# A change to a kernel

A Trainium2 kernel in raw Bass. Each change is traced through the code before it is run; then its result is given, and at the end why.

## The inputs

From the reference program:

~~~python
kernel_name = 'mk_decoder_preln_d4_seqx_r4_610c40'
~~~

The reference program's inputs, by name, type and shape:

~~~text
x: float32 [8, 256, 256]
ctx_1024: float32 [8, 256, 256]
mask_Bx1xSxS2_ik0: int32 [8, 1, 256, 256]
mask_Bx1xS2_ik0: int32 [8, 1, 256]
mask_BxS2_bk1: bool [8, 256]
L0_attn_in_proj_w: float32 [4864, 256]
L0_attn_in_proj_b: float32 [4864]
L0_attn_conv_w: float32 [2304, 4]
L0_attn_dt_bias: float32 [32]
L0_attn_A_log: float32 [32]
L0_attn_L: float32 [32, 15]
L0_attn_D: float32 [32]
L0_attn_norm_w: float32 [2048]
L0_attn_out_proj_w: float32 [256, 2048]
L0_attn_out_proj_b: float32 [256]
L0_xattn_Wq: float32 [256, 256]
L0_xattn_bq: float32 [256]
L0_xattn_Wk: float32 [256, 256]
L0_xattn_bk: float32 [256]
L0_xattn_Wv: float32 [256, 256]
L0_xattn_bv: float32 [256]
L0_xattn_Wo: float32 [256, 256]
L0_xattn_bo: float32 [256]
L0_ffn_gate_w: float32 [8, 256]
L0_ffn_gate_b: float32 [8]
L0_ffn_w1: float32 [8, 256, 256]
L0_ffn_b1: float32 [8, 256]
L0_ffn_w3: float32 [8, 256, 256]
L0_ffn_b3: float32 [8, 256]
L0_ffn_w2: float32 [8, 256, 256]
L0_ffn_b2: float32 [8, 256]
L0_ffn_ws1: float32 [512, 256]
L0_ffn_bs1: float32 [512]
L0_ffn_ws3: float32 [512, 256]
L0_ffn_bs3: float32 [512]
L0_ffn_ws2: float32 [256, 512]
L0_ffn_bs2: float32 [256]
L1_attn_Wq: float32 [256, 256]
L1_attn_Wk: float32 [256, 256]
L1_attn_Wv: float32 [256, 256]
L1_attn_Wo: float32 [256, 256]
L1_attn_bo: float32 [256]
L1_attn_w: float32 [16]
L1_attn_v: float32 [16]
L1_xattn_Wv: float32 [256, 256]
L1_xattn_Wk: float32 [256, 256]
L1_xattn_Wq: float32 [256, 256]
L1_xattn_Wo: float32 [256, 256]
L1_xattn_bo: float32 [256]
L1_ffn_w_gate: float32 [768, 256]
L1_ffn_w_up: float32 [768, 256]
L1_ffn_w_down: float32 [256, 768]
L2_attn_A: float32 [64]
L2_attn_B: float32 [64, 256]
L2_attn_C: float32 [256, 64]
L2_attn_D: float32 [256]
L2_attn_log_dt: float32 [256]
L2_ffn_switch_w: float32 [256, 8]
L2_ffn_switch_b: float32 [8]
L2_ffn_w1: float32 [8, 256, 1024]
L2_ffn_b1: float32 [8, 1024]
L2_ffn_w2: float32 [8, 1024, 256]
L2_ffn_b2: float32 [8, 256]
L3_attn_Wq: float32 [256, 256]
L3_attn_bq: float32 [256]
L3_attn_Wk: float32 [256, 256]
L3_attn_bk: float32 [256]
L3_attn_Wv: float32 [256, 256]
L3_attn_bv: float32 [256]
L3_attn_gamma: float32 [256]
L3_attn_beta: float32 [256]
L3_xattn_Wq: float32 [256, 512]
L3_xattn_Wkv: float32 [256, 1024]
L3_xattn_Wo: float32 [512, 256]
L3_xattn_ln_x_g: float32 [256]
L3_xattn_ln_x_b: float32 [256]
L3_xattn_ln_l_g: float32 [256]
L3_xattn_ln_l_b: float32 [256]
L3_xattn_ln_o_g: float32 [256]
L3_xattn_ln_o_b: float32 [256]
L3_ffn_gate_w: float32 [8, 256]
L3_ffn_we_gate: float32 [8, 256, 256]
L3_ffn_we_up: float32 [8, 256, 256]
L3_ffn_we_down: float32 [8, 256, 256]
L3_ffn_ws_gate: float32 [512, 256]
L3_ffn_ws_up: float32 [512, 256]
L3_ffn_ws_down: float32 [256, 512]
~~~

## The kernel

This version passes the check below. Parts that the changes do not touch are left out, as marked.

~~~python
from contextlib import ExitStack
import numpy as np
import concourse.bass as bass
from concourse import mybir
P = 128
B, T, D = 8, 256, 256
N = B * T
NT = N // P
KD = D // P
TB = T // P
BLK = 512
NBLK = N // BLK
# ... lines 13 to 35 left out
class Ring:
    def __init__(self, sig, name, bufs):
        self.filled, self.emptied, self.bufs = sig(name + "_filled"), sig(name + "_emptied"), bufs
        self.n_in = self.n_out = 0
    def claim(self, eng):
        if self.n_in >= len(self.bufs):
            eng.wait_ge(self.emptied, self.n_in - len(self.bufs) + 1)
        self.n_in += 1
        return self.bufs[(self.n_in - 1) % len(self.bufs)]
    def fill(self, ins):
        ins.then_inc(self.filled, 1)
    def take(self, eng):
        self.n_out += 1
        eng.wait_ge(self.filled, self.n_out)
        return self.bufs[(self.n_out - 1) % len(self.bufs)]
    def empty(self, ins):
        ins.then_inc(self.emptied, 1)
# ... lines 53 to 55 left out
    def link(self, ins):
        self.n += 1
        ins.then_inc(self.sem, 1)
        self.eng.wait_ge(self.sem, self.n)
# ... lines 60 to 68 left out
        self.banks = [ctx.enter_context(nc.psum_tensor(f"bank{i}", [P, BLK], F32)) for i in range(8)]
# ... lines 70 to 72 left out
        nc, sig = self.nc, Signals(self.nc, tag)
        with nc.Block() as block:
            @block.sync
            def _(sp):
                for dst, src in pairs[0::2]:
                    sp.dma_start(dst, src).then_inc(sig("loaded_sp"), 16)
                sp.wait_ge(sig("loaded_sp"), 16 * len(pairs[0::2]))
            @block.scalar
            def _(act):
                for dst, src in pairs[1::2]:
                    act.dma_start(dst, src).then_inc(sig("loaded_act"), 16)
                if len(pairs) > 1:
                    act.wait_ge(sig("loaded_act"), 16 * len(pairs[1::2]))
# ... lines 86 to 89 left out
    sig = Signals(nc, tag)
# ... lines 91 to 93 left out
        def _(pe):
            for n in range(NBLK):
                for k in range(KD):
                    bank = ring.claim(pe)
                    for j in range(4):
                        last = nc.tensor.transpose(bank[:, j * P:(j + 1) * P], src[:, 4 * n + j, k * P:(k + 1) * P], c.ident[:])
                    ring.fill(last)
        @block.scalar
        def _(act):
            for n in range(NBLK):
                for k in range(KD):
                    bank = ring.take(act)
                    ring.empty(nc.scalar.activation(dstT[:, k, n * BLK:(n + 1) * BLK], bank[:], ACT.Copy))
# ... lines 107 to 110 left out
    sig = Signals(nc, tag)
# ... lines 112 to 142 left out
            def _(pe):
                if dstT is not None:
                    for n in range(NBLK):
                        pe.wait_ge(sig("normed"), n + 1)
                        for k in range(KD):
                            bank = c.banks[2 * n + k]
                            for j in range(4):
                                last = nc.tensor.transpose(bank[:, j * P:(j + 1) * P], rows_of(n)[:, j, k * P:(k + 1) * P], c.ident[:])
                            last.then_inc(sig("transposed"), 1)
# ... lines 152 to 166 left out
def mixture(c, tag, n_routed, n_shared, M, gated, top, biases, renorm=False, capacity=None, parts=1):
    nc = c.nc
    E = n_routed * parts + n_shared
    R = n_routed
# ... lines 171 to 173 left out
    with ExitStack() as stack:
# ... lines 175 to 180 left out
        with ExitStack() as inner:
# ... lines 182 to 196 left out
            tmp = sc("tmp", [P, NT, R])
# ... lines 198 to 204 left out
            with nc.Block() as block:
# ... lines 206 to 232 left out
                def _(pool):
                    for n in range(NBLK):
                        pool.wait_ge(sig("xh"), n + 1)
                        cols = slice(n * BLK, (n + 1) * BLK)
                        nc.gpsimd.tensor_tensor(xl[:, :, cols], c.xT[:, :, cols], xh[:, :, cols].bitcast(F32), ALU.subtract)
                @block.scalar
                def _(act):
                    for n in range(NBLK):
                        cols = slice(n * BLK, (n + 1) * BLK)
                        nc.scalar.activation(xh[:, :, cols], c.xT[:, :, cols], ACT.Copy).then_inc(sig("xh"), 1)
                    act.wait_ge(sig("centred"), 1)
                    nc.scalar.activation(prob[:], prob[:], ACT.Exp).then_inc(sig("exp"), 1)
                    if biases:
                        act.wait_ge(sig("combT"), 1)
                        for i in range(4):
                            nc.scalar.activation(combT[:, 4 * i:4 * i + 4, :].rearrange("e t p -> e (t p)"),
                                                 c.banks[3 + i][0:E, :], ACT.Copy)
                @block.vector
                def _(dve):
# ... lines 252 to 284 left out
                    if capacity:
                        v.tensor_copy(tmp[:], assigned[:]).then_inc(sig("assigned"), 1)
# ... lines 287 to 309 left out
        silu = [sb(f"silu{i}", [P, BLK]) for i in range(2)] if gated else None
# ... lines 311 to 325 left out
                def _(pe):
                    for t in range(NT):
                        ring.fill(nc.tensor.matmul(ring.claim(pe)[:, 0:D], combT[:, t, :], down_b[:], start=True, stop=True))
                @block.vector
                def _(dve):
                    for t in range(NT):
                        bank = ring.take(dve)
                        ring.empty(nc.vector.tensor_tensor(c.x[:, t, :], bank[:, 0:D], c.x[:, t, :], ALU.add))
            sig.clear()
            sig.close()
        sig = Signals(nc, tag + "_w0")
        with nc.Block() as block:
            @block.sync
            def _(sp):
                fetch(sp, 0, 0, sig("raw0"))
                fetch(sp, 1, 1, sig("raw1"))
                sp.wait_ge(sig("raw1"), 16 * n_kinds)
            @block.gpsimd
            def _(pool):
                pool.wait_ge(sig("raw0"), 16 * n_kinds)
                split(pool, 0, sig("wh0"), sig("split0"))
        sig.clear()
        sig.close()
        sig = Signals(nc, tag + "_ex")
        steps = [(i, n) for i in range(2) for n in range(NBLK)]
        passes = ((0, 0), (0, 1), (1, 0))
        def turn(pair, more):
            with nc.Block() as block:
# ... lines 354 to 357 left out
                def _(sp):
                    if more:
                        fetch(sp, 0, pair * 2 + 2, sig("raw0"))
                        sp.wait_ge(sig("split1"), 1)
                        fetch(sp, 1, pair * 2 + 3, sig("raw1"))
                        sp.wait_ge(sig("raw1"), 16 * n_kinds)
# ... lines 364 to 398 left out
                def _(act):
                    if biases:
                        act.wait_ge(sig("b2"), 1)
                    for s, (i, n) in enumerate(steps):
                        for m in range(M):
                            q = s * M + m
                            if q >= 2:
                                act.wait_ge(lin_ring.emptied if gated else sig("hl"), q - 1)
# ... lines 407 to 410 left out
                def _(pool):
                    for s in range(len(steps)):
# ... lines 413 to 419 left out
                        if s == NBLK + 1 and more:
                            pool.wait_ge(sig("raw0"), 16 * n_kinds)
                            pool.wait_ge(out_ring.filled, 2 * NBLK)
                            split(pool, 0, sig("wh0"), sig("split0"))
                @block.vector
                def _(dve):
# ... lines 426 to 430 left out
                    def high(s):
                        i, n = steps[s]
                        for m in range(M):
                            q = s * M + m
                            if gated:
                                dve.wait_ge(up_ring.emptied, q + 1)
# ... lines 437 to 442 left out
                                dve.wait_ge(lin_ring.emptied, q + 1)
                            else:
                                dve.wait_ge(up_ring.emptied, q + 1)
                            if s >= 2 and m == 0:
                                dve.wait_ge(out_ring.filled, 2 * (s - 1))
                            nc.vector.tensor_copy(hh[s % 2][:, m, :], h[q % 2][:]).then_inc(sig("hh"), 1)
                    def add_out(s):
                        i, n = steps[s]
                        for half in range(2):
                            bank = out_ring.take(dve)
                            if s and half == 0:
                                dve.wait_ge(out_ring.emptied, 2 * s)
# ... lines 455 to 479 left out
def out_tail(c, sig, ring, C, heads_out, cT, wo, out_bank):
    KC = C // P
    def on_tensor(pe, evacuated):
# ... lines 483 to 488 left out
        for t in range(TB):
            pe.wait_ge(ring.emptied, evacuated + t + 1)
# ... lines 491 to 500 left out
def softmax_attention(c, tag, H, rows, MQ, KT, DV, kind, scale):
    nc, w = c.nc, c.dram
    NK, C = KT * P, H * DV
# ... lines 504 to 506 left out
    with ExitStack() as stack:
# ... lines 508 to 521 left out
        if not plain:
            wq, wk = sb("wq", [P, KD, MQ * P]), sb("wk", [P, KD, MQ * P])
            wv, wo = sb("wv", [P, KD, C]), sb("wo", [P, C // P, D])
# ... lines 525 to 566 left out
                def _(act):
                    nc.scalar.activation(ev[:], vh[:], ACT.Exp).then_inc(sig("exped"), 1)
                    act.wait_ge(sig("minus_wr"), 1)
                    for h in range(H):
                        nc.scalar.activation(rhat[:, h, :], rhat[:, h, :], ACT.Exp,
                                             bias=vh[:, h:h + 1]).then_inc(sig("exped"), 1)
            sig.clear()
            sig.close()
        sig = Signals(nc, tag)
        with nc.Fori(0, B // ROWS) as turn:
            with nc.Block() as block:
# ... lines 578 to 589 left out
                KC = C // P
# ... lines 591 to 611 left out
                def _(sp):
                    for r in range(ROWS if kind != "decay" else 0):
                        if r >= 2:
                            sp.wait_ge(sig("bias"), r - 1)
                        if kind == "pairs":
                            sp.dma_start(mask[r % 2][:], w["mask_pairs"][row_of(r)]).then_inc(sig(f"mask{r % 2}"), 16)
                        if kind == "plain":
                            sp.dma_start(mask[r % 2][:, 0, :], w["mask_keys"][row_of(r)].to_broadcast([P, NK])).then_inc(sig(f"mask{r % 2}"), 16)
                        if kind == "latent":
                            sp.dma_start(mask[r % 2][:, 0, :], w["mask_bool"][row_of(r)].to_broadcast([P, T])).then_inc(sig(f"mask{r % 2}"), 16)
                @block.tensor
                def _(pe):
# ... lines 624 to 651 left out
                    def attend(r):
# ... lines 653 to 655 left out
                        else:
                            pe.wait_ge(t_ring.emptied, t_at["project", r] + q_banks)
                            pe.wait_ge(s_ring.emptied, s_at["project", r] + k_banks)
                        for i in range(n + 3):
# ... lines 660 to 675 left out
                            if i >= 3:
# ... lines 677 to 680 left out
                                pe.wait_ge(t_ring.emptied, t_at["attend", r] + j + 1)
# ... lines 682 to 686 left out
                    def output(r):
# ... lines 688 to 697 left out
                        for t in range(TB):
                            pe.wait_ge(t_ring.emptied, t_at["output", r] + t + 1)
# ... lines 700 to 706 left out
                def _(act):
                    def project(r):
                        nc.scalar.activation(xb[r % 2][:], c.xT[:, :, bass.ts(row_of(r), T)], ACT.Copy).then_inc(sig("sliced_x"), 1)
                        if plain:
                            nc.scalar.activation(v[r % 2][:], c.ctx[:, bass.ts(row_of(r), TB), :], ACT.Copy).then_inc(sig("sliced_v"), 1)
# ... lines 712 to 718 left out
                    def attend(r):
                        for i in range(n + 1):
                            if i < n:
                                t, h = items[i]
                                nk, g = keys(t), r * n + i
                                act.wait_ge(s_ring.emptied, s_at["attend", r] + i + 1)
# ... lines 725 to 746 left out
                def _(dve):
                    ch = Chain(dve, sig("dve_chain"))
                    vec = nc.vector
                    def project(r):
# ... lines 751 to 755 left out
                        if kind == "pairs":
                            ch.link(vec.tensor_scalar(b_[:], m_[:], 0.0, -1.0, ALU.not_equal, ALU.add))
                            vec.tensor_scalar(b_[:], b_[:], 1e20 * scale, None, ALU.mult).then_inc(sig("bias"), 1)
# ... lines 759 to 789 left out
                    def output(r):
# ... lines 791 to 793 left out
                        for t in range(TB):
                            dve.wait_ge(sig("weighted"), r * n + H * (t + 1))
                            ch.link(vec.reciprocal(rs[:, t, :], rs[:, t, :]))
                            vec.tensor_tensor(heads_out[:, t, :].rearrange("p (h d) -> p h d", h=H),
                                              acc[t][:, 0:C].rearrange("p (h d) -> p h d", h=H),
                                              rs[:, t, :].unsqueeze(2).to_broadcast([P, H, DV]), ALU.mult).then_inc(sig("heads_out"), 1)
# ... lines 800 to 853 left out
def layer1_ffn(c):
# ... lines 855 to 859 left out
    with ExitStack() as stack:
# ... lines 861 to 864 left out
        def scale_of(ch, vec, t, factor=None):
# ... lines 866 to 874 left out
        def quantise(ch, vec, a, t, low=True):
# ... lines 876 to 910 left out
                def _(pool):
                    pool.wait_ge(sig("x_max"), 1)
                    nc.gpsimd.partition_all_reduce(s["x"][:, 0:1], s["x"][:, 0:1], P, bass.bass_isa.ReduceOp.max).then_inc(sig("x_all"), 1)
# ... lines 914 to 926 left out
                def _(act):
                    for n in order:
                        outer, inner_ = (MI, KD) if n != "down" else (KD, MI)
                        for i in range(inner_):
                            for o0 in range(0, outer, 4):
                                bank = ring.take(act)
                                cnt = min(4, outer - o0) * P
                                ring.empty(nc.scalar.activation(wT[n][:, i, o0 * P:o0 * P + cnt], bank[:, 0:cnt], ACT.Copy))
            sig.clear()
            sig.close()
        sig = Signals(nc, "L1f_u")
# ... lines 938 to 942 left out
                def _(pe):
                    for m in range(MI):
                        for n, ring in (("up", u_ring), ("gate", g_ring)):
                            bank = ring.claim(pe)
                            for k in range(KD):
                                last = nc.tensor.matmul(bank[:], wT[n][:, k, m * P:(m + 1) * P], c.xT[:, k, bass.ts(t, BLK)],
                                                        start=(k == 0), stop=(k == KD - 1))
                            ring.fill(last)
                @block.scalar
                def _(act):
                    for m in range(MI):
                        bank = u_ring.take(act)
                        u_ring.empty(nc.scalar.activation(up[:, m, bass.ts(t, BLK)], bank[:], ACT.Copy, scale=s["x"][:, 1:2]))
                @block.vector
                def _(dve):
                    for m in range(MI):
                        bank = g_ring.take(dve)
                        g_ring.empty(nc.vector.tensor_scalar(gate[:, m, bass.ts(t, BLK)], bank[:], s["x"][:, 1:2], None, ALU.mult))
            sig.clear()
        sig.close()
        with ExitStack() as inner:
# ... lines 964 to 967 left out
            with nc.Block() as block:
# ... lines 969 to 1036 left out
                def _(act):
                    for m in range(MI):
                        act.wait_ge(sig("gate_q"), m + 1)
                        if m >= 2:
                            act.wait_ge(sig("weighed"), m - 1)
                        nc.scalar.activation(sg[m % 2][:], gate[:, m, :], ACT.Sigmoid, scale=s["gate"][:, 1:2]).then_inc(sig("sigmoid"), 1)
            sig.clear()
            sig.close()
        sig = Signals(nc, "L1f_d")
# ... lines 1046 to 1048 left out
            def _(pe):
                for t in range(0, NT, 2):
                    bank = ring.claim(pe)
                    for j in range(2):
                        for m in range(MI):
                            last = nc.tensor.matmul(bank[:, j * D:(j + 1) * D], gate[:, m, (t + j) * P:(t + j + 1) * P], wT["down"][:, m, :],
                                                    start=(m == 0), stop=(m == MI - 1))
                    ring.fill(last)
            @block.vector
            def _(dve):
                for t in range(0, NT, 2):
                    bank = ring.take(dve)
                    xs = c.x[:, t:t + 2, :].rearrange("p t d -> p (t d)")
                    ring.empty(nc.vector.scalar_tensor_tensor(out=xs, in0=bank[:], scalar=s["out"][:, 1:2], in1=xs,
                                                              op0=ALU.mult, op1=ALU.add))
        sig.clear()
        sig.close()
def layer2_attn(c):
# ... lines 1067 to 1074 left out
    with ExitStack() as stack:
# ... lines 1076 to 1078 left out
        with ExitStack() as inner:
# ... lines 1080 to 1088 left out
            with nc.Block() as block:
                @block.gpsimd
                def _(pool):
                    nc.gpsimd.memset(u[:], 0.0).then_inc(sig("zeroed"), 1)
                @block.tensor
                def _(pe):
                    for k in range(KD):
                        last = nc.tensor.matmul(c.banks[0][:, 0:S], ones[:], cm[:, k, :], start=(k == 0), stop=(k == KD - 1))
                    last.then_inc(sig("c_sum"), 1)
                @block.vector
                def _(dve):
                    ch = Chain(dve, sig("dve_chain"))
                    vec = nc.vector
                    vec.tensor_tensor(la[:], power[:].unsqueeze(2).to_broadcast([P, L, S]),
                                      am[:].unsqueeze(1).to_broadcast([P, L, S]), ALU.mult).then_inc(sig("exponents"), 1)
# ... lines 1104 to 1111 left out
                def _(act):
                    nc.scalar.activation(ldt[:], ldt[:], ACT.Exp).then_inc(sig("dt"), 1)
                    act.wait_ge(sig("dt"), 1)
                    act.wait_ge(sig("exponents"), 1)
                    for k in range(KD):
                        nc.scalar.activation(ex[k][:], la[:], ACT.Exp, scale=ldt[:, k:k + 1]).then_inc(sig("powers"), 1)
                    act.wait_ge(sig("zeroed"), 1)
                    for k in range(KD):
                        nc.scalar.activation(u[:, k, :, PAD:PAD + T], c.xT[:, k, :].rearrange("p (b t) -> p b t", b=B), ACT.Copy)
# ... lines 1121 to 1124 left out
        sig = Signals(nc, "L2a")
        with nc.Block() as block:
# ... lines 1127 to 1129 left out
            def _(act):
                for k in range(KD):
                    for i, l in enumerate(ON_TENSOR):
                        nc.scalar.activation(diag[:, k, i, :], c.ident[:], ACT.Copy, scale=taps[:, k, l:l + 1]).then_inc(sig("diagonal"), 1)
            @block.tensor
            def _(pe):
# ... lines 1136 to 1144 left out
                for t in range(0, NT, 2):
                    bank = c.banks[t // 2]
                    for j in range(2):
                        for k in range(KD):
                            tt = t + j
# ... lines 1150 to 1175 left out
def layer3_attn(c):
    nc, w = c.nc, c.dram
    H, DH = 16, 16
    with ExitStack() as stack:
# ... lines 1180 to 1182 left out
        wqk, wv = sb("wqk", [P, KD, 2 * D]), sb("wv", [P, KD, D])
# ... lines 1184 to 1187 left out
        qk, rot, tmp = sb("qk", [P, TB, 2, D]), sb("rot", [P, TB, 2, D]), sb("tmp", [P, TB, 2, D])
# ... lines 1189 to 1199 left out
        sig = Signals(nc, "L3a")
        with nc.Fori(0, B) as b:
            with nc.Block() as block:
                qk_bank, v_bank, sum_bank, kv_bank, turn_bank, out_bank = c.banks[0:2], c.banks[2], c.banks[3], c.banks[4], c.banks[5], c.banks[6]
                @block.scalar
                def _(act):
                    nc.scalar.activation(xb[:], c.xT[:, :, bass.ts(b, T)], ACT.Copy).then_inc(sig("sliced"), 1)
                    for t in range(TB):
                        act.wait_ge(sig("biased"), t + 1)
                        nc.scalar.activation(qk[:, t], qk[:, t], ACT.Gelu).then_inc(sig("gelu"), 1)
                    act.wait_ge(sig("turned"), 1)
                    nc.scalar.activation(qrT[:], turn_bank[:].rearrange("p (k t) -> p k t", k=KD), ACT.Copy).then_inc(sig("q_feat"), 1)
                    act.wait_ge(sig("var_eps"), 1)
                    nc.scalar.activation(rstd[:, :, 1], rstd[:, :, 0], ACT.Sqrt).then_inc(sig("std"), 1)
# ... lines 1214 to 1247 left out
                def _(dve):
                    ch = Chain(dve, sig("dve_chain"))
                    vec = nc.vector
                    for t in range(TB):
                        dve.wait_ge(sig("qk"), t + 1)
                        vec.tensor_tensor(qk[:, t].rearrange("p a d -> p (a d)"), qk_bank[t][:], bqk[:], ALU.add).then_inc(sig("biased"), 1)
# ... lines 1254 to 1265 left out
                    vec.tensor_tensor(rot[:], rot[:], tmp[:], ALU.add).then_inc(sig("rotated"), 1)
# ... lines 1267 to 1275 left out
                    vec.tensor_tensor(kv[:], kv_bank[:, 0:T].rearrange("p (m e) -> p m e", m=KD),
                                      diag[:].unsqueeze(1).to_broadcast([P, KD, P]), ALU.mult).then_inc(sig("kv_heads"), 1)
# ... lines 1278 to 1302 left out
def layer0_xattn(c):
    nc, w = c.nc, c.dram
    H, DH, MQ = 16, 16, 4
    normalise(c, "n0x", c.x, dstT=c.xT)
    with ExitStack() as stack:
# ... lines 1308 to 1325 left out
        sig = Signals(nc, "L0x")
        with nc.Fori(0, B) as b:
            with nc.Block() as block:
# ... lines 1329 to 1333 left out
                def _(pe):
# ... lines 1335 to 1349 left out
                    for i in range(H + 2):
# ... lines 1351 to 1361 left out
                        if i >= 2:
                            h = i - 2
                            hs = slice(h * DH, (h + 1) * DH)
                            pe.wait_ge(s_ring.emptied, h + 1)
# ... lines 1366 to 1369 left out
                            nc.tensor.matmul(acc_bank[:, late], a[:, 2 * P:3 * P], ft[:, 1, 1, hs], start=False, stop=True).then_inc(sig("weighted"), 1)
                    tail_pe(pe, 0)
                @block.scalar
                def _(act):
                    nc.scalar.activation(src[0][:], c.xT[:, :, bass.ts(b, T)], ACT.Copy).then_inc(sig("sliced"), 1)
                    act.wait_ge(sig("negative"), 1)
                    nc.scalar.activation(eT[:], eT[:], ACT.Exp).then_inc(sig("exp"), 1)
                    act.wait_ge(sig("negative"), 2)
                    nc.scalar.activation(et[:], et[:], ACT.Exp).then_inc(sig("exp"), 1)
                    tail_act(act)
# ... lines 1380 to 1426 left out
def layer0_attn(c):
    nc, w = c.nc, c.dram
    H, HD, DI, KC = 32, 64, 2048, 4
    MH = H * 16 // P
    MX = 18
    NG, GC = 4, BLK
    normalise(c, "n0a", c.x, dstT=c.xT)
    xt = c.ctxT[:].rearrange("p k n -> p (k n)").rearrange("p (t e) -> p t e", t=TB)
    v = c.ctx[:].rearrange("p a d -> p (a d)").rearrange("p (t e) -> p t e", t=TB)
    yzT = c.ctx[:].rearrange("p a d -> p (a d)").rearrange("p (k t) -> p k t", t=T)
    with ExitStack() as stack:
# ... lines 1438 to 1441 left out
        conv = sb("conv", [P, MX, KC])
        lcol, nega, dtb = sb("lcol", [P, MH]), sb("nega", [P, MH]), sb("dtb", [P, MH])
        dh, bo = sb("dh", [P, H]), sb("bo", [P, D])
# ... lines 1445 to 1456 left out
        xc = [sb(f"xc{i}", [P, 2, KC - 1 + T]) for i in range(3)]
        xf = [sb(f"xf{i}", [P, 2, T]) for i in range(3)]
        bc = sb("bc", [P, 2, T])
        pre, sp, ex1 = sb("pre", [P, 2, MH, T]), sb("sp", [P, 2, MH, T]), sb("soft", [P, 2, MH, T])
        gcT, g, R = sb("gcT", [P, MH, T]), ex1[:, 0], ex1[:, 1]
        dt, gc, lam0, lam8 = (sb(n, [P, TB, H]) for n in ("dt", "gc", "lam0", "lam8"))
        ngc, coef = sb("ngc", [P, TB, H]), sb("coef", [P, TB, H])
        sfac, tfac = sb("sfac", [P, H]), sb("tfac", [P, H])
        qkd, qko, qdiag = sb("qkd", [P, TB, P]), sb("qko", [P, P]), sb("qdiag", [P, TB])
        wv = sb("wv", [P, DI])
# ... lines 1467 to 1472 left out
        tmp, y = spare[:, 0:GC], spare[:, GC:2 * GC].rearrange("p (t d) -> p t d", t=TB)
        zb = [spare[:, 2 * GC:3 * GC], spare[:, 3 * GC:4 * GC]]
        ss = sb("ss", [P, TB, 4])
        sig = Signals(nc, "L0a_c")
        with nc.Block() as block:
            @block.scalar
            def _(act):
                nc.scalar.activation(nega[:], nega[:], ACT.Exp).then_inc(sig("a"), 1)
# ... lines 1481 to 1492 left out
                    vec.tensor_scalar(wout[:, k, :], wout[:, k, :], norm[:, k:k + 1], None, ALU.mult)
        sig.clear()
        sig.close()
        sig = Signals(nc, "L0a")
        with nc.Fori(0, B) as b:
# ... lines 1498 to 1504 stand in the diff
                @block.tensor
                def _(pe):
                    mm, tp = nc.tensor.matmul, nc.tensor.transpose
                    def project(p):
                        bank = ra.claim(pe)
                        for j in range(2):
                            for k in range(KD):
                                last = mm(bank[:, j * T:(j + 1) * T], wx[:, k, (2 * p + j) * P:(2 * p + j + 1) * P], xb[:, k, :],
                                          start=(k == 0), stop=(k == KD - 1))
# ... lines 1514 to 1524 stand in the diff
                            bank = ra.claim(pe)
                            for j in range(2):
                                for k in range(KD):
                                    last = mm(bank[:, j * T:(j + 1) * T], wd[:, i, k, (m + j) * P:(m + j + 1) * P], xb[:, k, :],
                                              start=(k == 0), stop=(k == KD - 1))
                            ra.fill(last)
                    for p in range(3):
                        project(p)
                    pe.wait_ge(sig("silu"), 1)
                    mm(qk_bank[:, 0:T], bc[:, 0, 0:P], bc[:, 1, :], start=True, stop=True)
                    mm(qk_bank[:, T:T + P], bc[:, 0, P:T], bc[:, 1, P:T], start=True, stop=True).then_inc(sig("qk"), 1)
                    for n, a in enumerate((sp[:, 1], sp[:, 0], gcT)):
                        pe.wait_ge(sig("rows"), (1, 1, 2)[n])
# ... lines 1538 to 1545 left out
                    pe.wait_ge(sig("gc_tok"), 1)
                    mm(off_bank[:, 0:H], last_row[:], gc[:, 0, :], start=True, stop=True).then_inc(sig("total"), 1)
                    turn(NPX - 2)
                    turn(NPX - 1)
                    pe.wait_ge(sig("R"), 1)
                    for i in range(NPH + 2):
# ... lines 1552 to 1557 left out
                        if 1 <= i <= NPH:
                            bank = ra.claim(pe)
                            pe.wait_ge(sig("ru"), i)
                            mm(bank[:], vm[:], ru[(i - 1) % 2][:].rearrange("p j t -> p (j t)"), start=True, stop=False)
                            ra.fill(mm(bank[:].rearrange("p (j t) -> p j t", t=P), ident16[:],
                                       never16[:].unsqueeze(1).to_broadcast([P, 4, P]), start=False, stop=True))
                        if i >= 2:
                            q = i - 2
                            if q % 4 == 0:
# ... lines 1567 to 1575 stand in the diff
                                for t in range(TB):
                                    last = mm(y_bank[t][:, (h % 8) * HD:(h % 8 + 1) * HD], att[q % 2][:, j, t * P:(t + 1) * P],
                                              v[:, t, h * HD:(h + 1) * HD], start=True, stop=True)
                            last.then_inc(sig("weighted"), 1)
                    for gi in range(NG):
                        for t in range(TB):
# ... lines 1582 to 1585 left out
                    for k in range(0, DI // P, 2):
                        bank = ra.claim(pe)
                        pe.wait_ge(sig("gated"), 2 * (k // 4) + 2)
# ... lines 1589 to 1592 left out
                    pe.wait_ge(ra.emptied, A_EXP + NPH + DI // P // 2)
# ... lines 1594 to 1596 left out
                                      start=(k == 0), stop=(k == DI // P - 1))
                    last.then_inc(sig("projected"), 1)
                @block.scalar
                def _(act):
                    a = nc.scalar.activation
                    ch = Chain(act, sig("act_chain"))
# ... lines 1603 to 1614 stand in the diff
                        for m in range(0, MH, 2):
                            bank = ra.take(act)
                            for j in range(2):
                                last = a(pre[:, i, m + j, :], bank[:, j * T:(j + 1) * T], ACT.Identity, bias=bd[:, i, m + j:m + j + 1],
                                         scale=lcol[:, m + j:m + j + 1] if i == 0 else 1.0)
                            ra.empty(last)
                    act.wait_ge(ra.emptied, 4)
                    ch.link(a(ex1[:], pre[:], ACT.Abs))
                    ch.link(a(ex1[:], ex1[:], ACT.Exp, scale=-1.0))
# ... lines 1624 to 1638 stand in the diff
                    for i in range(NPH):
                        bank = ra.take(act)
                        if i >= 2:
                            act.wait_ge(sig("att"), i - 1)
                        for j in range(2):
# ... lines 1644 to 1647 left out
                    for i in range(NG * TB):
                        act.wait_ge(sig("zb"), i + 1)
                        a(zb[i % 2], zb[i % 2], ACT.Silu).then_inc(sig("z_silu"), 1)
                    act.wait_ge(sig("gated"), NG * TB)
                    for k in range(0, DI // P, 2):
                        bank = ra.take(act)
                        ra.empty(a(yzT[:, k:k + 2, :], bank[:].rearrange("p (k t) -> p k t", k=2), ACT.Copy))
                    for t in range(TB):
                        a(wv[:], xt[:, t, :], ACT.Square, accum_out=ss[:, t, 0:1]).then_inc(sig("squares"), 1)
# ... lines 1657 to 1692 stand in the diff
                    dve.wait_ge(sig("rows"), 1)
                    vec.tensor_scalar(R, sp[:, 0], 1e-9, None, ALU.max).then_inc(sig("lam_floor"), 1)
                    for m in range(MH):
                        last = vec.tensor_scalar(g[:, m, :], sp[:, 1, m, :], nega[:, m:m + 1], None, ALU.mult)
                    ch.link(last)
                    for m in range(MH):
                        for t in range(TB):
                            ts = slice(t * P, (t + 1) * P)
                            last = vec.tensor_tensor_scan(gcT[:, m, ts], ones[:], g[:, m, ts], 0.0, ALU.mult, ALU.add)
# ... lines 1702 to 1711 stand in the diff
                        bank = rv.take(dve)
                        rv.empty(vec.tensor_copy(dt[:, t, :], heads(bank, 0)))
                    for t in range(TB):
                        bank = rv.take(dve)
                        vec.tensor_copy(lam0[:, t, :], heads(bank, 0))
                        rv.empty(vec.tensor_copy(lam8[:, t, :], heads(bank, 8)))
# ... lines 1718 to 1720 left out
                    dve.wait_ge(rv.emptied, 6)
                    vec.sem_inc(sig("gc_tok"), 1)
# ... lines 1723 to 1725 left out
                    vec.tensor_tensor(dtmp[:, 0, :], qk_bank[:, 0:P], idw, ALU.mult)
                    ch.link(vec.tensor_tensor(dtmp[:, 1, :], qk_bank[:, T:T + P], idw, ALU.mult))
                    ch.link(vec.tensor_reduce(qdiag[:], dtmp, AX.X, ALU.add))
                    vec.tensor_copy(qkd[:, 0, :], qk_bank[:, 0:P])
                    vec.tensor_copy(qkd[:, 1, :], qk_bank[:, T:T + P])
# ... lines 1731 to 1763 stand in the diff
                            if i >= 2:
                                dve.wait_ge(ra.filled, A_EXP + i - 1)
                            ins = vec.tensor_tensor(ru[i % 2][:], bank[:].rearrange("p (j t) -> p j t", j=2),
                                                    um[:].unsqueeze(1).to_broadcast([P, 2, T]), ALU.mult)
                            ins.then_inc(sig("ru"), 1)
                            dve.wait_ge(sig("ru"), i + 1)
                            vec.sem_inc(rv.emptied, 1)
                        if i >= 1:
                            q = i - 1
                            dve.wait_ge(ra.emptied, A_EXP + q + 1)
                            if q >= 2:
                                dve.wait_ge(sig("weighted"), q - 1)
                            vec.tensor_tensor(att[q % 2][:], ex[q % 2][:], qkd[:].rearrange("p t s -> p (t s)").unsqueeze(1).to_broadcast([P, 2, T]),
                                              ALU.mult).then_inc(sig("att"), 1)
                            if q % 4 == 3:
                                combine(q // 4)
                    n = 0
                    for gi in range(NG):
# ... lines 1782 to 1793 stand in the diff
                    dve.wait_ge(sig("rms"), 1)
                    ch.link(vec.reciprocal(ss[:, :, 3], ss[:, :, 2]))
                    dve.wait_ge(sig("projected"), 1)
                    for t in range(TB):
                        last = vec.scalar_tensor_tensor(out=y[:, t, :], in0=off_bank[:, t * D:(t + 1) * D], scalar=ss[:, t, 3:4], in1=bo[:],
# ... lines 1799 to 1803 left out
def pack(inputs):
    i = {k: np.asarray(v) for k, v in inputs.items()}
    a = {}
    def rows(w):
# ... lines 1808 to 1928 left out
        sig = Signals(nc, "last")
        with nc.Block() as block:
            @block.sync
            def _(sp):
                sp.dma_start(out, c.x[:]).then_inc(sig("stored"), 16)
                sp.wait_ge(sig("stored"), 16)
# ... lines 1935 to 1947 left out
~~~

## The check

Each version is built for the chip and then run in the instruction-level simulator with its race detector on. The run must end, and the outputs must be finite and agree with the reference within bounds. A version can fail by a data race, a semaphore race, a deadlock, NaN or inf, wrong values, a read of memory that it has not written, or a refusal by the build. The simulator fills memory that was never written with NaN and refuses most reads of bytes that still belong to an earlier tile.

## Change 1, to the kernel above

~~~diff
--- before.py
+++ after.py
@@ -1498,7 +1498,9 @@
             with nc.Block() as block:
                 ra = Ring(sig, "ra", c.banks[0:2])
                 rv = Ring(sig, "rv", c.banks[2:4])
+                rx = Ring(sig, "rx", c.banks[5:7])
                 qk_bank, y_bank, off_bank = c.banks[4], c.banks[5:7], c.banks[7]
+                across = (c.banks[7], c.banks[4])
                 NPX = MX // 2
                 NPH = H // 2
                 A_EXP = 4 + NPX
@@ -1514,11 +1516,11 @@
                         ra.fill(last)
                     def turn(p):
                         pe.wait_ge(sig("silu"), p + 1)
-                        bank = rv.claim(pe)
+                        bank = rx.claim(pe)
                         for t in range(TB):
                             for j in range(2):
                                 last = tp(bank[:, t * T + j * P:t * T + (j + 1) * P], xf[p % 3][:, j, t * P:(t + 1) * P], c.ident[:])
-                        rv.fill(last)
+                        rx.fill(last)
                     pe.wait_ge(sig("sliced"), 1)
                     for i in range(2):
                         for m in range(0, MH, 2):
@@ -1567,9 +1569,11 @@
                                 gi = q // 4
                                 if gi == 0:
                                     pe.wait_ge(sig("wv"), 1)
-                                else:
-                                    pe.wait_ge(sig("combined"), gi)
-                                mm(off_bank[:], qko[:], wv[:, gi * GC:(gi + 1) * GC], start=True, stop=True)
+                                if gi >= 2:
+                                    pe.wait_ge(sig("across_used"), gi - 1)
+                                mm(across[gi % 2][:], qko[:], wv[:, gi * GC:(gi + 1) * GC], start=True, stop=True)
+                                if gi:
+                                    pe.wait_ge(sig("y_used"), gi)
                             pe.wait_ge(sig("att"), q + 1)
                             for j in range(2):
                                 h = 2 * q + j
@@ -1603,12 +1607,23 @@
                     def biased(p):
                         bank = ra.take(act)
                         if p >= 3:
-                            act.wait_ge(sig("conv"), p - 2)
+                            act.wait_ge(sig("conv"), 2 * (p - 2))
                         for j in range(2):
                             last = a(xc[p % 3][:, j, KC - 1:], bank[:, j * T:(j + 1) * T], ACT.Identity, bias=bx[:, 2 * p + j:2 * p + j + 1])
                         ra.empty(last)
+                    def first_tap(p):
+                        act.wait_ge(ra.emptied, 4 + p + 1)
+                        if p >= 4:
+                            act.wait_ge(rx.filled, p - 3)
+                        elif p == 3:
+                            act.wait_ge(sig("silu"), 1)
+                        for j in range(2):
+                            a(xf[p % 3][:, j, :], xc[p % 3][:, j, 0:T], ACT.Copy, scale=conv[:, 2 * p + j, 0:1]).then_inc(sig("tap"), 1)
+                    def take_x(p):
+                        bank = rx.take(act)
+                        rx.empty(a(xt[:, :, (p - 1) * T:p * T], bank[:].rearrange("p (t e) -> p t e", t=TB), ACT.Copy))
                     def silu(p):
-                        act.wait_ge(sig("conv"), p + 1)
+                        act.wait_ge(sig("conv"), 2 * p + 2)
                         a((bc if p == 0 else xf[p % 3])[:], xf[p % 3][:], ACT.Silu).then_inc(sig("silu"), 1)
                     a(xb[:], c.xT[:, :, bass.ts(b, T)], ACT.Copy).then_inc(sig("sliced"), 1)
                     for i in range(2):
@@ -1624,15 +1639,20 @@
                     a(ex1[:], ex1[:], ACT.Ln, bias=1.0).then_inc(sig("log1p"), 1)
                     biased(0)
                     biased(1)
+                    first_tap(0)
                     act.wait_ge(sig("lam_floor"), 1)
                     a(R, R, ACT.Ln).then_inc(sig("lnlam"), 1)
+                    first_tap(1)
                     silu(0)
-                    biased(2)
-                    silu(1)
-                    silu(2)
-                    for p in range(3, NPX):
+                    for p in range(2, NPX):
                         biased(p)
-                        silu(p)
+                        first_tap(p)
+                        silu(p - 1)
+                        if p >= 4:
+                            take_x(p - 3)
+                    silu(NPX - 1)
+                    for p in range(NPX - 3, NPX):
+                        take_x(p)
                     act.wait_ge(sig("total_diff"), 1)
                     a(sfac[:], sfac[:], ACT.Exp).then_inc(sig("factors"), 1)
                     a(tfac[:], tfac[:], ACT.Exp).then_inc(sig("factors"), 1)
@@ -1657,36 +1677,46 @@
                         act.wait_ge(sig("squares"), t + 1)
                     act.wait_ge(sig("mean_sq"), 1)
                     a(ss[:, :, 2], ss[:, :, 1], ACT.Sqrt).then_inc(sig("rms"), 1)
+                @block.gpsimd
+                def _(pool):
+                    tt = nc.gpsimd.tensor_tensor
+                    by_head = lambda a, n: a.rearrange("p t (h d) -> p t h d", h=n)
+                    pool.wait_ge(sig("lnlam"), 1)
+                    tt(R, R, pre[:, 0], ALU.min).then_inc(sig("capped"), 1)
+                    pool.wait_ge(sig("capped"), 1)
+                    pool.wait_ge(sig("rows"), 2)
+                    tt(R, R, gcT[:], ALU.add).then_inc(sig("R"), 1)
+                    for p in range(1, NPX):
+                        pool.wait_ge(rx.emptied, p)
+                        if p == 1:
+                            pool.wait_ge(sig("gc_tok"), 1)
+                            pool.wait_ge(sig("coef"), 1)
+                        cs, hs = slice((p - 1) * T, p * T), slice((p - 1) * 4, p * 4)
+                        tt(by_head(v[:, :, cs], 4), by_head(xt[:, :, cs], 4), dt[:, :, hs].unsqueeze(3).to_broadcast([P, TB, 4, HD]),
+                           ALU.mult).then_inc(sig("v"), 1)
+                        pool.wait_ge(sig("v"), p)
+                        tt(by_head(xt[:, :, cs], 4), by_head(xt[:, :, cs], 4), coef[:, :, hs].unsqueeze(3).to_broadcast([P, TB, 4, HD]),
+                           ALU.mult).then_inc(sig("direct"), 1)
+                    pool.wait_ge(sig("combined"), NG)
+                    for n in range(NG * TB):
+                        pool.wait_ge(sig("z_silu"), n + 1)
+                        cs = slice(n // TB * GC, (n // TB + 1) * GC)
+                        tt(xt[:, n % TB, cs], xt[:, n % TB, cs], zb[n % 2], ALU.mult).then_inc(sig("gated"), 1)
                 @block.vector
                 def _(dve):
                     ch = Chain(dve, sig("dve_chain"))
                     vec = nc.vector
                     def convolve(p):
-                        dve.wait_ge(ra.emptied, 4 + p + 1)
-                        if p >= 4:
-                            dve.wait_ge(rv.filled, 6 + p - 3)
-                        elif p == 3:
-                            dve.wait_ge(sig("silu"), 1)
-                        for j in range(2):
-                            m = 2 * p + j
-                            ch.link(vec.tensor_scalar(xf[p % 3][:, j, :], xc[p % 3][:, j, 0:T], conv[:, m, 0:1], None, ALU.mult))
-                            for i in range(1, KC):
-                                ins = vec.scalar_tensor_tensor(out=xf[p % 3][:, j, :], in0=xc[p % 3][:, j, i:i + T], scalar=conv[:, m, i:i + 1],
-                                                               in1=xf[p % 3][:, j, :], op0=ALU.mult, op1=ALU.add)
-                                if j == 1 and i == KC - 1:
-                                    ins.then_inc(sig("conv"), 1)
+                        for i in range(1, KC):
+                            for j in range(2):
+                                m = 2 * p + j
+                                if i == 1:
+                                    dve.wait_ge(sig("tap"), m + 1)
                                 else:
-                                    ch.link(ins)
-                    def take_x(p):
-                        bank = rv.take(dve)
-                        cs = slice((p - 1) * T, p * T)
-                        vec.tensor_copy(xt[:, :, cs], bank[:].rearrange("p (t e) -> p t e", t=TB))
-                        for t in range(TB):
-                            hs = slice((p - 1) * 4, p * 4)
-                            last = vec.tensor_tensor(v[:, t, cs].rearrange("p (h d) -> p h d", h=4),
-                                                     bank[:, t * T:(t + 1) * T].rearrange("p (h d) -> p h d", h=4),
-                                                     dt[:, t, hs].unsqueeze(2).to_broadcast([P, 4, HD]), ALU.mult)
-                        rv.empty(last)
+                                    dve.wait_ge(sig("add_tap"), 4 * p + 2 * (i - 2) + j + 1)
+                                vec.scalar_tensor_tensor(out=xf[p % 3][:, j, :], in0=xc[p % 3][:, j, i:i + T], scalar=conv[:, m, i:i + 1],
+                                                         in1=xf[p % 3][:, j, :], op0=ALU.mult,
+                                                         op1=ALU.add).then_inc(sig("conv" if i == KC - 1 else "add_tap"), 1)
                     dve.wait_ge(sig("log1p"), 1)
                     f = lambda a: a.rearrange("p i m t -> p (i m t)")
                     vec.scalar_tensor_tensor(out=f(sp[:]), in0=f(pre[:]), scalar=0.0, in1=f(ex1[:]), op0=ALU.max, op1=ALU.add).then_inc(sig("rows"), 1)
@@ -1702,10 +1732,6 @@
                     last.then_inc(sig("rows"), 1)
                     convolve(0)
                     convolve(1)
-                    dve.wait_ge(sig("lnlam"), 1)
-                    dve.wait_ge(sig("rows"), 2)
-                    ch.link(vec.tensor_tensor(R, R, pre[:, 0], ALU.min))
-                    vec.tensor_tensor(R, R, gcT[:], ALU.add).then_inc(sig("R"), 1)
                     convolve(2)
                     heads = lambda bank, j: bank[:].rearrange("p (h j) -> p h j", j=16)[:, :, j]
                     for t in range(TB):
@@ -1731,33 +1757,31 @@
                     vec.tensor_copy(qko[:], qk_bank[:, P:T])
                     ch.link(vec.tensor_tensor(coef[:], dt[:], lam0[:], ALU.mult))
                     ch.link(vec.tensor_tensor(coef[:], coef[:], qdiag[:].unsqueeze(2).to_broadcast([P, TB, H]), ALU.mult))
-                    ch.link(vec.tensor_tensor(coef[:], coef[:], dh[:].unsqueeze(1).to_broadcast([P, TB, H]), ALU.add))
+                    vec.tensor_tensor(coef[:], coef[:], dh[:].unsqueeze(1).to_broadcast([P, TB, H]), ALU.add).then_inc(sig("coef"), 1)
                     for p in range(3, NPX):
                         convolve(p)
-                        take_x(p - 2)
-                    take_x(NPX - 2)
-                    take_x(NPX - 1)
                     dve.wait_ge(sig("total"), 1)
                     vec.tensor_tensor(sfac[:], off_bank[:, 0:H], gc[:, 0, :], ALU.subtract)
                     vec.tensor_copy(tfac[:], gc[:, 1, :]).then_inc(sig("total_diff"), 1)
                     dve.wait_ge(sig("factors"), 2)
                     ch.link(vec.tensor_tensor(tfac[:], tfac[:], lam8[:, 1, :], ALU.mult))
-                    dve.wait_ge(rv.emptied, 6 + NPX - 1)
+                    dve.wait_ge(sig("v"), NPX - 1)
                     vec.tensor_tensor(wv[:].rearrange("p (h d) -> p h d", h=H), v[:, 0, :].rearrange("p (h d) -> p h d", h=H),
                                       sfac[:].unsqueeze(2).to_broadcast([P, H, HD]), ALU.mult).then_inc(sig("wv"), 1)
                     def combine(gi):
                         dve.wait_ge(sig("weighted"), 4 * gi + 4)
                         cs, hs = slice(gi * GC, (gi + 1) * GC), slice(gi * 8, gi * 8 + 8)
                         by_head = lambda a: a.rearrange("p (h d) -> p h d", h=8)
-                        for t in range(TB):
-                            last = vec.tensor_tensor(by_head(xt[:, t, cs]), by_head(xt[:, t, cs]), coef[:, t, hs].unsqueeze(2).to_broadcast([P, 8, HD]), ALU.mult)
-                        ch.link(last)
-                        vec.tensor_tensor(by_head(tmp), by_head(off_bank[:]), tfac[:, hs].unsqueeze(2).to_broadcast([P, 8, HD]), ALU.mult)
+                        if gi == 0:
+                            dve.wait_ge(sig("direct"), NPX - 1)
                         for t in range(TB):
                             last = vec.tensor_tensor(xt[:, t, cs], xt[:, t, cs], y_bank[t][:], ALU.add)
-                        last.then_inc(sig("combined"), 1)
-                        dve.wait_ge(sig("combined"), gi + 1)
-                        ch.link(vec.tensor_tensor(xt[:, 1, cs], xt[:, 1, cs], tmp, ALU.add))
+                        last.then_inc(sig("y_used"), 1)
+                        vec.tensor_tensor(by_head(tmp), by_head(across[gi % 2][:]), tfac[:, hs].unsqueeze(2).to_broadcast([P, 8, HD]),
+                                          ALU.mult).then_inc(sig("across_used"), 1)
+                        dve.wait_ge(sig("y_used"), gi + 1)
+                        dve.wait_ge(sig("across_used"), gi + 1)
+                        vec.tensor_tensor(xt[:, 1, cs], xt[:, 1, cs], tmp, ALU.add).then_inc(sig("combined"), 1)
                     for i in range(NPH + 1):
                         if i < NPH:
                             bank = rv.take(dve)
@@ -1782,12 +1806,12 @@
                         for t in range(TB):
                             bank = rv.take(dve)
                             cs = slice(gi * GC, (gi + 1) * GC)
+                            if n >= 2:
+                                dve.wait_ge(sig("gated"), n - 1)
                             ins = vec.tensor_tensor(zb[n % 2], bank[:], bz[:, cs], ALU.add)
                             ins.then_inc(sig("zb"), 1)
                             dve.wait_ge(sig("zb"), n + 1)
                             vec.sem_inc(rv.emptied, 1)
-                            dve.wait_ge(sig("z_silu"), n + 1)
-                            vec.tensor_tensor(xt[:, t, cs], xt[:, t, cs], zb[n % 2], ALU.mult).then_inc(sig("gated"), 1)
                             n += 1
                     dve.wait_ge(sig("squares"), TB)
                     vec.tensor_scalar(ss[:, :, 1], ss[:, :, 0], 1.0 / DI, 1e-5, ALU.mult, ALU.add).then_inc(sig("mean_sq"), 1)
~~~

### Trace

**Step 1, hunks in order.**
- Banks: adds `rx = Ring(sig, "rx", c.banks[5:7])`, the same banks as `y_bank`, and `across = (c.banks[7], c.banks[4])`, which are `off_bank` and `qk_bank`.
- PE `turn`: moves from `rv` to `rx`.
- PE group start: product goes to `across[gi % 2]`, with waits on `across_used` and `y_used`.
- ACT: `conv` thresholds double; adds `first_tap` (writes `xf`, increments `tap`) and `take_x` (rx bank to `xt`).
- ACT order: `first_tap`, `silu` and `take_x` interleave.
- Pool block: R, `v`, `xt*coef` and gating.
- DVE: `convolve` keeps taps 1 to 3; `take_x`, R, coefficient and gating work is removed; `coef`, `y_used`, `across_used` and a `gated` wait appear.

**Step 2, convolution counts.** MH = 32*16/128 = 4 and NPX = 9. For p=0, `first_tap` raises `tap` to 2. DVE at i=1 waits `tap` m+1, that is 1 and 2. The i=1 and i=2 instructions raise `add_tap` to 4 in the order (1,0), (1,1), (2,0), (2,1).
- At i=2 the waits are 4p+j+1 = 1, 2, the i=1 results. At i=3 they are 3, 4, the i=2 results.
- `conv` rises twice per p. `silu(p)` waits 2p+2, the count after both halves.
- For p=4 the waits are `tap` 9, 10 and `add_tap` 17 to 20. For p=8 they are `tap` 17, 18, `add_tap` 33 to 36, and `conv` 18 for the last silu.

Each read-after-write on DVE therefore has a wait.

**Step 3, may `xc` or `xf` be overwritten early?** `biased(3)` waits `conv` 2, the end of p=0. DVE reached that through `tap`, so ACT's own read of `xc[0]` is also over. `first_tap(p)` waits `ra.emptied` 4+p+1; four fills precede the x pairs, so that is `biased(p)` done, and DVE inherits it through `tap`. `first_tap(3)` overwrites `xf[0]`, last read by `silu(0)`, with `silu` 1 waited. `first_tap(4)` waits `rx.filled` 1, which is `turn(1)`, the last reader of `xf[1]`; `turn(1)` itself waited `silu` 2. `first_tap(8)` waits 5, `turn(5)`, slot 2. The slots agree.

**Step 4, deadlock among ACT, DVE and PE?** ACT: `first_tap(0)`, wait `lam_floor`, Ln, `first_tap(1)`, `silu(0)`. DVE gives `lam_floor` and the scan before `convolve(0)`, so both move. `convolve(2)` needs `first_tap(2)`, which follows `silu(0)`, already satisfiable.

PE lines 1538 to 1545 are left out, so the exact interleaving of `project(3..8)` and `turn(1..6)` is not printed. The final `turn(NPX - 2)`, `turn(NPX - 1)` and the old DVE order fit `project(p)`, `turn(p-2)`. With that order, at p=5 `turn(3)` needs `rx.emptied` 1, from `take_x(1)` in ACT's p=4 trip. That trip needs `project(4)` and `turn(1)`, both earlier on PE. At p=8 `first_tap` needs `turn(5)`, which needs `silu(5)` and `take_x(3)`, both from ACT's p=6 trip. `turn(7)` follows `gc_tok`, a DVE signal not depending on x turns. ACT takes five in the loop and three after: eight fills, eight takes. No cycle appears on this order.

**Step 5, banks 5 and 6 serve both `rx` and y.** Could PE write y while ACT still reads an x block? At q=0 PE waits `wv` 1. DVE issues `wv` after `v` 8; Pool's eighth `v` follows `rx.emptied` 8. All ACT reads are over.

Reuse between groups: for gi=1, PE waits `y_used` 1, incremented by the second DVE add that reads `y_bank`; for gi=3 it waits 3. The first add is covered because VectorE is a strict FIFO, as the Trainium skill's tensor-engine page states.

**Step 6, banks 7 and 4.** Group 0 writes bank 7; the `sfac` subtraction that reads the total precedes `wv` on DVE. Group 1 writes bank 4; every `qk_bank` read precedes `wv` too. Group 2 waits `across_used` 1, group 3 waits 2: the last readers of banks 7 and 4. `combine(gi)` waits `weighted` 4gi+4, which follows the group's product in PE order, and the skill's tensor page says matmuls complete in program order. The final projection into `off_bank` follows the `gated` waits, hence `combined` 4, hence all `across_used`. PE and DVE never meet in one bank here.

**Step 7, is PE stuck on `y_used`?** At i=6 PE waits `y_used` 1. `combine(0)` runs at DVE i=4 and needs `weighted` 4, given by PE at i=5, which needs `ru` 5 and `att` 4; both are issued by DVE before the combine. It advances, and gi=3 repeats this at i=14.

**Step 8, Pool operands.** All are SBUF; the PSUM page forbids GpSimd any PSUM operand, and ACT's `take_x` puts the x block in `xt` first. Shapes: `[P, 2, 4, 64]` for all three operands, three free dimensions; the skill describes `s3s3d3_tt` as three 3-D patterns, with partitions counted separately, so it fits. Who writes the bytes? `dt` by DVE before `gc_tok`; `coef` before `coef`; `xt` before `rx.emptied` p; `pre` by ACT before `lnlam`; `gcT` before `rows` 2. R's two Pool instructions are separated by `capped`. PE still waits `R` 1.

**Step 9, `xt` from take to gate.** Pool writes `v`, waits `v` p, then scales `xt` and raises `direct`. `combine(0)` waits `direct` 8 before any add, and later groups inherit it. The tmp add waits both `y_used` and `across_used` gi+1. Rows and columns agree: eight blocks of 256 cover 2048, with four heads each, matching `hs`.

**Step 10, `tmp` lost its link.** After `combine(0)` at i=4 no wait names `combined` on DVE; can `combine(1)` overwrite `tmp` while the add reads it? Between them, at i=5 to 7, DVE waits `ru` i+1 on its own later instruction. FIFO order places the add before those. Between groups 2 and 3 the trips i=13 to 15 do the same. Ordered.

**Step 11, gating.** n=0 and 1 use fresh `zb` slots. For n=2 DVE waits `gated` 1, Pool's read of slot 0; n=7 waits 6, slot 1's read at n=5. Pool reads after `z_silu` n+1, and multiplies `xt[:, n % TB, ...]` in group n//TB, the same order as DVE's loop. PE's transposes wait 2*(k//4)+2, both rows of the group. ACT overwrites `v` as `yzT` after `gated` 8, which implies all `weighted` increments.

**Step 12, ring parity and semaphores.** `rv` loses eight fills and eight takes; the visible constant `6 + NPX - 1` went too, while `rv.emptied` 6 still names the first six. Each new semaphore has one incrementing engine. The clear in lines 1799 to 1803 is left out; all new names come from `sig`, as the old ones do.

**Step 13, weighing.** No fault was found in the printed lines. The riskiest new access is y on the rx banks, closed by `dve.wait_ge(sig("v"), NPX - 1)` ahead of `wv`. The remaining doubt is the unseen PE interleaving. The forecast is a pass.

Verdict before the run: it passes the check (chance of passing: 88 in 100).

### Result

The version was refused by the build.

~~~text
AssertionError: tensor_tensor on nc.gpsimd: min with in0 dt.float32, in1 dt.float32 and out dt.float32 has no Pool-engine datapath: with a floating-point out the Pool engine runs only pow, or add, subtract and mult on floating-point inputs (neuron-cc: NCC_IBIR766 "the Pool engine only supports pow/add/subtract/mult for float TensorTensor", or NCC_IXCG966 / NCC_IXCG083 when in0 is a 32- or 64-bit integer); use nc.vector.tensor_tensor
  line 1968, in kernel: program(nc, dram, out, sorted(LAYERS))
  line 1947, in program: layer0_attn(c)
  line 1680, in layer0_attn: @block.gpsimd
  line 1685, in _: tt(R, R, pre[:, 0], ALU.min).then_inc(sig("capped"), 1)
~~~

## Trying a fix

The message is an assertion raised while the kernel is built: on nc.gpsimd a `tensor_tensor` with a float32 output allows only pow, add, subtract and mult, and `min` is none of them. Line 1685 is `tt(R, R, pre[:, 0], ALU.min)`, set off when the change moved R's cap from DVE to Pool. Step 8 checked spaces and shapes but not the operation. A repair can run the cap on VectorE between `lnlam` and Pool's addition of `gcT`, still raising `capped`. Placing it after `convolve(1)` restores its old position; VectorE has then already passed `tap` counts that follow the `Ln` on ACT. Pool's addition then needs `capped` 1 and `rows` 2. The other printed Pool `tensor_tensor` calls use subtract, add or mult, so no other printed call repeats the slip.

~~~diff
--- before.py
+++ after.py
@@ -1682,6 +1682,4 @@
                     tt = nc.gpsimd.tensor_tensor
                     by_head = lambda a, n: a.rearrange("p t (h d) -> p t h d", h=n)
-                    pool.wait_ge(sig("lnlam"), 1)
-                    tt(R, R, pre[:, 0], ALU.min).then_inc(sig("capped"), 1)
                     pool.wait_ge(sig("capped"), 1)
                     pool.wait_ge(sig("rows"), 2)
@@ -1733,4 +1731,6 @@
                     convolve(0)
                     convolve(1)
+                    dve.wait_ge(sig("lnlam"), 1)
+                    vec.tensor_tensor(R, R, pre[:, 0], ALU.min).then_inc(sig("capped"), 1)
                     convolve(2)
                     heads = lambda bank, j: bank[:].rearrange("p (h j) -> p h j", j=16)[:, :, j]
~~~

The refused call leaves Pool, and its remaining operations are add and mult. `capped` still rises once, now from VectorE, so Pool reads R only after the cap. No cycle arises: ACT issues the `Ln` after `first_tap(0)` and `lam_floor`, before the `first_tap(1)` that `convolve(1)` needs. The risk is a fault that the refusal hid, such as a rule on Pool's broadcast operands or the unprinted order of `project` and `turn`. Chance of passing: 83 in 100.

The patched version passed the check.

The run confirms that with the cap on VectorE the version builds and passes, so the patch cures the fault for the check; it was not run on a chip. It gives up one part of the change, since VectorE again waits for `lnlam` ahead of `convolve(2)`, and Pool keeps the addition, `v`, coefficient and gating work. The pass covers the unprinted PE order only as part of the whole, and no run tested a single hunk alone.

## Why change 1 failed

The rule that decides the case comes from the build's own message: an elementwise instruction on Pool with a floating-point output has to use an operation for which that engine has a datapath. The assertion fires while the Pool block is traced, so no wait or count could have helped. Before the change these lines were protected because the cap ran on the Vector engine, where the same operation on the same operands was accepted.

On a chip. The build refuses this version, so no program exists and nothing reaches a chip.

The trace in hindsight. Step 8 went wrong. It took up "Pool operands" and checked memory, shapes and writers, and even said "R's two Pool instructions are separated by `capped`", but never set the ALU operation of each `tt(...)` beside what the engine can run. It treated an operation legal on `nc.vector` as legal on `nc.gpsimd`. In the printed lines of the kernel before the change, Pool's only `tensor_tensor` operation is `subtract`, so `min`, `add` and `mult` all needed a check. Step 13 carried that gap into the forecast: it named the unseen PE interleaving as the remaining doubt, while the fault stood in a printed line.

Step 8 also leaned on `s3s3d3_tt`, a layout that the Trainium skill gives for the Vector engine, to settle Pool's pattern ranks. The patched version keeps those operands, so the conclusion held for the check, though the reason was borrowed from another engine.

Steps 5 and 10 let strict FIFO order stand for completion order, which are different claims. The patched version keeps those lines and the check raised no objection.

To carry over. When a change moves an elementwise `tensor_tensor` from the Vector engine to GpSimd, check the ALU operation and dtypes of every moved call, as well as its memory and shape. By this build's message, a `tensor_tensor` with a floating-point output on Pool allows only pow, or add, subtract and mult on floating-point inputs.
